# A change to a kernel

A Trainium2 kernel in raw Bass for eight cores. Each change is traced through the code before it is run; then its result is given, and at the end why.

## The inputs

From the reference program:

~~~python
kernel_name = 'mk_decoder_postln_d2_seqx_r8_7922b2'
~~~

The reference program's inputs, by name, type and shape, before any split over the cores:

~~~text
x: float32 [4, 256, 256]
itok_BxS_13_99985: int32 [4, 256]
ctx_2048: float32 [4, 256, 256]
pos_BxS2: int32 [4, 256]
itok_BxS_4096_4607: int32 [4, 256]
L0_attn_W_in: float32 [256, 1024]
L0_attn_conv_w: float32 [512, 1, 3]
L0_attn_conv_b: float32 [512]
L0_attn_W_x: float32 [512, 160]
L0_attn_W_dt: float32 [128, 512]
L0_attn_b_dt: float32 [512]
L0_attn_A_log: float32 [512, 16]
L0_attn_D: float32 [512]
L0_attn_W_out: float32 [512, 256]
L0_ffn_in_gamma: float32 [256]
L0_ffn_in_beta: float32 [256]
L0_ffn_agg_w: float32 [256, 256]
L0_ffn_agg_b: float32 [256]
L0_ffn_pn_gamma: float32 [256]
L0_ffn_pn_beta: float32 [256]
L0_ffn_d1_w: float32 [256, 1024]
L0_ffn_d1_b: float32 [1024]
L0_ffn_d2_w: float32 [1024, 256]
L0_ffn_d2_b: float32 [256]
L0_ffn_bc_w: float32 [256, 256]
L0_ffn_bc_b: float32 [256]
L0_ffn_gate_w: float32 [256, 256]
L0_ffn_gate_b: float32 [256]
L0_ffn_out_gamma: float32 [256]
L0_ffn_out_beta: float32 [256]
L1_attn_in_proj_w: float32 [10304, 256]
L1_attn_conv_w: float32 [6144, 1, 4]
L1_attn_conv_b: float32 [6144]
L1_attn_dt_bias: float32 [64]
L1_attn_A_log: float32 [64]
L1_attn_D: float32 [64]
L1_attn_norm_w: float32 [4096]
L1_attn_out_proj_w: float32 [256, 4096]
L1_xattn_Wq: float32 [2048, 256]
L1_xattn_Wk: float32 [512, 256]
L1_xattn_Wv: float32 [512, 256]
L1_xattn_Wo: float32 [256, 2048]
L1_xattn_q_norm_w: float32 [128]
L1_xattn_k_norm_w: float32 [128]
L1_ffn_router_weight: float32 [8, 256]
L1_ffn_gate_up_proj: float32 [8, 352, 256]
L1_ffn_down_proj: float32 [8, 256, 176]
L1_ffn_sh_gate_w: float32 [704, 256]
L1_ffn_sh_up_w: float32 [704, 256]
L1_ffn_sh_down_w: float32 [256, 704]
L1_ffn_shared_gate_w: float32 [1, 256]
~~~

## The kernel

This version passes the check below. Parts that the changes do not touch are left out, as marked.

~~~python
from contextlib import ExitStack
import numpy as np
import concourse.bass as bass
from concourse import mybir
F32 = mybir.dt.float32
F32R = mybir.dt.float32r
BF16 = mybir.dt.bfloat16
I32 = mybir.dt.int32
U32 = mybir.dt.uint32
ALU = mybir.AluOpType
ACT = mybir.ActivationFunctionType
AX = mybir.AxisListType
P = 128
CORES = 8
BATCH, SEQ, DM = 4, 256, 256
PAIR = CORES // BATCH
TOK = SEQ
NT = TOK // P
KC = DM // P
LN_EPS = 1e-5
FF_EPS = 1e-6
MI, MS, MR = 512, 16, 128
MC = MI // P
SH, SP, SG, SK, CS = 64, 64, 8, 4, 32
# ... lines 25 to 47 left out
class Link:
    def __init__(self, eng, sem):
        self.eng, self.sem, self.n = eng, sem, 0
    def mark(self, ins):
        self.n = self.n + 1
        return ins.then_inc(self.sem, 1)
    def wait(self, but=0):
        self.eng.wait_ge(self.sem, self.n - but)
    def __call__(self, ins):
        self.mark(ins)
# ... lines 58 to 62 left out
def rsqrt_seed(v, link, out, half, sign=1):
# ... lines 64 to 67 left out
def rsqrt_on_vector(v, link, out, var, tmp, eps, scale=1.0):
    half, part = tmp
# ... lines 70 to 75 left out
def refine(v, link, root, minus_half, part):
    n = root.shape[-1]
    each = [slice(j, j + 1) for j in range(n)]
    link.wait()
    for c in each:
        link.mark(v.scalar_tensor_tensor(out=part[:, c], in0=root[:, c], scalar=minus_half[:, c], in1=root[:, c], op0=ALU.mult, op1=ALU.mult))
    for c in each:
        link.wait(but=n - 1)
        link.mark(v.scalar_tensor_tensor(out=root[:, c], in0=part[:, c], scalar=1.5, in1=root[:, c], op0=ALU.add, op1=ALU.mult))
    link.wait()
def rsqrt_of_half(v, link, out, half, part):
    n = out.shape[-1]
    each = [slice(j, j + 1) for j in range(n)]
    rsqrt_seed(v, link, out, half, sign=-1)
    for _ in range(NEWTON):
        for c in each:
            link.wait(but=n - 1)
            link.mark(v.scalar_tensor_tensor(out=part[:, c], in0=out[:, c], scalar=half[:, c], in1=out[:, c], op0=ALU.mult, op1=ALU.mult))
        for c in each:
            link.wait(but=n - 1)
            link.mark(v.scalar_tensor_tensor(out=out[:, c], in0=part[:, c], scalar=1.5, in1=out[:, c], op0=ALU.subtract, op1=ALU.mult))
    link.wait()
def rsqrt_wide(v, link, out, half, tmp):
    part, _ = tmp
# ... lines 100 to 102 left out
        link(v.scalar_tensor_tensor(out=part, in0=part, scalar=-1.0, in1=half, op0=ALU.mult, op1=ALU.mult))
        link(v.scalar_tensor_tensor(out=out, in0=part, scalar=1.5, in1=out, op0=ALU.add, op1=ALU.mult))
# ... lines 105 to 107 left out
        link(v.scalar_tensor_tensor(out=part, in0=half, scalar=-1.0, in1=out, op0=ALU.mult, op1=ALU.mult))
        link(v.tensor_tensor(part, part, out, ALU.mult))
        link(v.scalar_tensor_tensor(out=out, in0=part, scalar=1.5, in1=out, op0=ALU.add, op1=ALU.mult))
# ... lines 111 to 115 left out
class Tokens:
    def __init__(self, sb, name, n, parts):
        self.n = n
        self.tok = sb(name + "_tok", [P, n, DM])
        self.feat = sb(name + "_feat", [P, KC, n * P])
        if parts:
            self.hi, self.lo = sb(name + "_hi", [P, KC, n * P], F32R), sb(name + "_lo", [P, KC, n * P], F32R)
class Shared:
    def __init__(self, nc, ctx, out):
        sb = lambda name, shape, dt=F32: ctx.enter_context(nc.sbuf_tensor(name, shape, dt))
        self.nc, self.ctx, self.out = nc, ctx, out
        self.stored = self.sem("stored")
        self.all = Tokens(sb, "x", NT, parts=True)
# ... lines 129 to 133 left out
        self.thought_up, self.thought_down = ahead_thought_steps(self, self.thought_ctx)
# ... lines 135 to 138 left out
        self.ident = sb("ident", [P, P])
# ... lines 140 to 146 left out
        self.psum = ctx.enter_context(nc.psum_tensor("psum", [P, 8, 512], F32))
# ... lines 148 to 151 left out
    def keep_clock(self, pe, bank, products):
        for _ in range(products):
            pe.matmul(self.psum[:, bank, 0:P], self.ones[:, :], self.ones[:, :], start=True, stop=True)
    def tmp(self, n, parts=P):
        return [self.rs_tmp[0:parts, k, 0:n] for k in range(2)]
class PostNorm:
    def __init__(self, sh, tag, x, banks, order=(0, 1)):
        self.sh, self.x, self.banks, self.order = sh, x, banks, order[0:x.n]
        self.y_ready = sh.sem(f"{tag}_y_ready")
        self.link = sh.sem(f"{tag}_norm_link")
# ... lines 162 to 167 left out
        tok, sh = self.x.tok, self.sh
# ... lines 169 to 180 left out
    def split(self, v):
        for t in range(self.x.n):
            part = (slice(None), slice(None), slice(t * P, (t + 1) * P))
            v.wait_ge(self.x_feat_ready, t + 1)
            v.tensor_copy(self.x.hi[part], self.x.feat[part]).then_inc(self.hi_ready, 1)
            v.wait_ge(self.hi_ready, t + 1)
            v.tensor_tensor(self.x.lo[part], self.x.feat[part], self.x.hi[part], ALU.subtract).then_inc(self.lo_ready, 1)
    def vector(self, v, add=None, one_by_one=False):
        sh, tok, n = self.sh, self.x.tok, self.x.n
        link = Link(v, self.link)
# ... lines 191 to 193 left out
        else:
            for t in range(n):
                v.wait_ge(self.y_ready, t + 1)
                link.mark(add(t) if add else v.tensor_tensor(tok[:, t, :], tok[:, t, :], sh.psum[:, self.banks[t], 0:DM], ALU.add))
            for t in range(n):
                link.wait(but=n - 1)
                link.mark(v.bn_stats(sh.stats[:, t, :], tok[:, t, :]))
# ... lines 201 to 204 left out
        minus_half, part = sh.tmp(n)
        link.mark(minus_half_of(v, minus_half, sh.mean_var[:, 0:n, 1], LN_EPS))
# ... lines 207 to 216 left out
    def turn(self, pe, t):
        pe.wait_ge(self.normed, self.order.index(t) + 1)
        for c in range(KC):
            mm = pe.transpose(self.sh.psum[:, self.banks[t], c * P:(c + 1) * P],
                              self.x.tok[:, t, c * P:(c + 1) * P], self.sh.ident[:, :])
# ... lines 222 to 226 left out
    def scalar(self, act, then=None):
        self.root(act, slice(0, self.x.n), self.x.n)
# ... lines 229 to 232 left out
    def take(self, act, t):
        act.wait_ge(self.turned, self.order.index(t) + 1)
        act.activation(self.x.feat[:, :, t * P:(t + 1) * P],
                       self.sh.psum[:, self.banks[t], 0:DM].rearrange("p (c n) -> p c n", c=KC),
                       ACT.Copy).then_inc(self.x_feat_ready, 1)
def columns(table):
    at, out = 0, {}
    for name, n in table.items():
        out[name] = slice(at, at + n)
        at += n
    return out, at
# ... lines 244 to 250 stand in the diff
    with ExitStack() as ctx:
# ... lines 252 to 258 stand in the diff
        small = sb("m_small", [P, n_small])
        neg_a = sb("m_a", [P, MC, MS])
        diag_d = sb("m_diag_d", [P, MC, P])
        u, gate, dt, dtu, acc, soft = (sb("m_" + n, [P, MC, TOK]) for n in ("u", "gate", "dt", "dtu", "acc", "soft"))
        dt_in = sb("m_dt_in", [P, TOK])
# ... lines 264 to 270 stand in the diff
        x_loaded, small_loaded, wx_loaded, wdt_loaded, wz_loaded, wo_loaded = (s("m_" + n) for n in (
            "x_loaded", "small_loaded", "wx_loaded", "wdt_loaded", "wz_loaded", "wo_loaded"))
        w_loaded = [s(f"m_w_loaded{m}") for m in range(MC)]
        const_made, diag_made = s("m_const_made"), s("m_diag_made")
        proj_done, acc_made, conv_done, u_done, gate_mm, gate_done = (s("m_" + n) for n in (
# ... lines 276 to 282 stand in the diff
        decay_ready, drive_ready, scan_done, read_ready, summed = (s("m_" + n) for n in (
            "decay_ready", "drive_ready", "scan_done", "read_ready", "summed"))
        y_gated, v_link = s("m_y_gated"), s("m_v_link")
        eps_made = s("m_eps_made")
        resets_made, z_kept, c_mm = s("m_resets_made"), s("m_z_kept"), s("m_c_mm")
        c_far_loaded, far_ready = s("m_c_far_loaded"), s("m_far_ready")
        near = [n for n in range(MS) if n not in FAR]
        first_made, rest_made, second_made, third_made = (s("m_" + n) for n in (
            "first_made", "rest_made", "second_made", "third_made"))
        sh.kv_hi_made, ctx_hi_made, ctx_lo_made = (s("m_" + n) for n in ("kv_hi_made", "ctx_hi_made", "ctx_lo_made"))
# ... lines 293 to 295 left out
        norm = PostNorm(sh, "m", sh.all, banks=(0, 1))
        psum = sh.psum
        th, PARTED = sh.thought, 4
        masks = sh.masks
        cut = th.d1.n // PARTED
        HO = FH // P
        w_kv, kv_hi = (w[:, :, :, :].rearrange("p c g n -> p (c g n)") for w in [sh.attention.kv] + sh.attention.kv_parts[:1])
        def piece_at(q):
            i, j = divmod(q, PARTED)
            return (th.d1, th.d2)[i], slice(j * cut, (j + 1) * cut)
        def make_third(pool, q):
            w, piece = piece_at(q)
            pool.wait_ge(rest_made, q + 1)
            pool.wait_ge(second_made, q + 1)
            pool.tensor_tensor(w.parts[2][:, piece], w.rest[:, piece], w.parts[1][:, piece], ALU.subtract).then_inc(third_made, 1)
# ... lines 311 to 317 stand in the diff
        block = Programs()
        def drive_by(eng, n, row, part=slice(0, MC)):
            shape = [P, part.stop - part.start, TOK]
            return eng.tensor_tensor(drive[:, n % SLOTS, part, :], dtu[:, part, :], row.unsqueeze(1).broadcast_to(shape), ALU.mult)
# ... lines 322 to 339 stand in the diff
            for i, (n, end) in enumerate(zip(PIECES, PIECES[1:])):
# ... lines 341 to 347 stand in the diff
            sp.dma_start(w_out[:, :, :], io["m_w_out"]).then_inc(wo_loaded, 16)
            sp.dma_start(sh.all.tok[:, :, :], io["x_tok"]).then_inc(wo_loaded, 16)
            sh.experts.load(sp, io)
            sh.attention.load(sp, io)
            sh.thought.load(sp, io)
        @block.gpsimd
        def _(pool):
            pool.memset(sh.ones[:, :], 1.0).then_inc(const_made, 1)
            pool.memset(sh.ident[:, :], 0.0).then_inc(const_made, 1)
# ... lines 357 to 359 left out
            pool.affine_select(out=sh.ident[:, :], in_=sh.ident[:, :], compare_op=ALU.not_equal, fill=1.0,
                               base=0, pattern=[[-1, P]], channel_multiplier=1).then_inc(const_made, 1)
            def take_first(q):
                w, piece = piece_at(q)
                pool.wait_ge(first_made, q + 1)
                if q >= PARTED:
                    pool.wait_ge(sums_made, 2 * (q - PARTED + 1))
                pool.tensor_tensor(w.rest[:, piece], w.rest[:, piece], w.parts[0][:, piece], ALU.subtract).then_inc(rest_made, 1)
            def read_far_out(n):
                j = FAR.index(n)
                pool.wait_ge(scan_done, n + 1)
                if j == 0:
                    pool.wait_ge(c_far_loaded, 16 * len(FAR))
                else:
                    pool.wait_ge(summed, FAR[j - 1] + 1)
                pool.tensor_tensor(read_far[:, :, :], state[:, n % SLOTS, :, :], c_far(j).unsqueeze(1).broadcast_to([P, MC, TOK]),
# ... lines 376 to 382 stand in the diff
                if n - 2 in FAR:
                    read_far_out(n - 2)
                elif n in TAKEN:
                    take_first(TAKEN.index(n))
            for q in range(PARTED):
                make_third(pool, q)
            for q in range(PARTED, 2 * PARTED):
                take_first(q)
        def split_late(pool):
# ... lines 392 to 394 left out
            for q in range(PARTED, 2 * PARTED):
                make_third(pool, q)
            pool.wait_ge(ctx_hi_made, 1)
            pool.tensor_tensor(lo[:, :, :], sh.ctx_own[:, :, :], hi[:, :, :], ALU.subtract).then_inc(ctx_lo_made, 1)
            pool.wait_ge(third_made, 2 * PARTED)
            pool.wait_ge(ctx_lo_made, 1)
        sh.split_late, sh.wait_thirds = split_late, lambda eng: eng.wait_ge(third_made, 2 * PARTED)
        @block.tensor
# ... lines 403 to 409 stand in the diff
                mm = pe.matmul(psum[:, C + k % 2, 0:TOK], sh.ident[0:2 * MS, MS + n:MS + n + 1].broadcast_to([2 * MS, P]), bc[:, :],
                               start=True, stop=True)
                mm.then_inc(c_mm, 1)
            pe.wait_ge(const_made, 1)
            sh.keep_clock(pe, Y, 8)
            pe.wait_ge(x_loaded, 16)
            for m in range(MC):
                pe.wait_ge(w_loaded[m], 16)
                project(m, psum[:, m, 0:TOK]).then_inc(proj_done, 1)
            pe.wait_ge(wx_loaded, 16)
            for k in range(MC):
                pe.wait_ge(u_done, k + 1)
                for rows, bank, done in ((slice(0, MR), DT_IN, dt_in_mm), (slice(MR, MR + 2 * MS), BC, bc_mm)):
                    mm = pe.matmul(psum[0:rows.stop - rows.start, bank, 0:TOK], w_x[:, k, rows], u[:, k, :],
                                   start=k == 0, stop=k == MC - 1)
                    if k == MC - 1:
                        mm.then_inc(done, 1)
            pe.wait_ge(dt_in_ready, 1)
            pe.wait_ge(wdt_loaded, 16)
            for m in range(MC):
# ... lines 430 to 436 stand in the diff
                pe.matmul(half_bank(Y, m), diag_d[:, m, :], u[:, m, :], start=m % 2 == 0, stop=False, skip_group_check=True)
            pe.wait_ge(wz_loaded, 16)
            for m in range(MC):
                mm = project(MC + m, half_bank(Z, m))
                if m % 2:
# ... lines 442 to 445 left out
            for n in range(MS):
# ... lines 447 to 449 left out
                for h, part in enumerate(HALVES):
                    if n == MS - 1:
# ... lines 452 to 454 left out
                    src = read_far[:, part, :] if far else read[:, near.index(n) % 2, part, :]
                    mm = pe.matmul(psum[:, Y + h, :], sh.ident[:, :], src.rearrange("p m n -> p (m n)"),
                                   start=False, stop=n == MS - 1, skip_group_check=True)
                    if n == MS - 1:
# ... lines 459 to 464 left out
            def output(k, t):
                return pe.matmul(psum[:, t, 0:DM], gate[:, k, t * P:(t + 1) * P], w_out[:, k, :], start=k == 0, stop=k == MC - 1)
            pe.wait_ge(y_gated, 1)
            for k in range(MC // 2):
# ... lines 469 to 471 left out
            for t in range(NT):
                for k in range(MC // 2, MC):
# ... lines 474 to 476 left out
            pe.wait_ge(third_made, PARTED)
# ... lines 478 to 481 left out
        def _(act):
            sh.bring_in(act, ACT.Silu)
            act.wait_ge(small_loaded, 16)
            def step(m, exists):
                if exists(0):
                    act.wait_ge(proj_done, m + 1)
                    act.activation(acc[:, m, :], psum[:, m, 0:TOK], ACT.Identity, bias=small[:, col["conv_b"]][:, m:m + 1],
                                   scale=small[:, col["conv_w"]][:, 3 * m + 1:3 * m + 2]).then_inc(acc_made, 1)
                if exists(1):
                    act.wait_ge(conv_done, m)
                    act.activation(u[:, m - 1, :], acc[:, m - 1, :], ACT.Silu).then_inc(u_done, 1)
            pipeline(MC, step, 1)
# ... lines 494 to 498 left out
            for h, part in enumerate(HALVES):
# ... lines 500 to 509 left out
            def make_second(q):
                w, piece = piece_at(q)
                act.wait_ge(rest_made, q + 1)
                act.activation(w.parts[1][:, piece], w.rest[:, piece], ACT.Copy).then_inc(second_made, 1)
            for n in range(MS):
                if n == 1:
                    act.wait_ge(first_driven, 1)
                if n >= 2:
                    act.wait_ge(scan_done, n - 1)
                for m in range(MC):
                    if n == 0 and m % (MC // 2) == 0:
                        act.wait_ge(dt_ready, m // (MC // 2) + 1)
                    a = act.activation(half_bank(decay_bank(n), m)[:, 1:TOK], dt[:, m, 1:TOK], ACT.Exp, scale=neg_a[:, m, n:n + 1])
                a.then_inc(decay_ready, 1)
                if n == 0:
# ... lines 525 to 536 stand in the diff
                    act.activation(soft[:, c % MC, :], th.d2_w[:, c, :], ACT.Identity, accum_out=th.d2_mean[:, c:c + 1]).then_inc(sums_made, 1)
                if SECOND_FROM <= n < SECOND_FROM + PARTED:
                    make_second(n - SECOND_FROM)
            act.wait_ge(z_kept, 2)
            sh.bring_in(act, ACT.Silu)
            for part in HALVES:
                act.activation(gate[:, part, :], gate[:, part, :], ACT.Silu).then_inc(gate_done, 1)
            for q in range(PARTED, 2 * PARTED):
# ... lines 545 to 551 left out
        def _(v):
# ... lines 553 to 555 left out
            for m in range(MC):
                v.wait_ge(acc_made, m + 1)
                a, x = acc[:, m, :], psum[:, m, 0:TOK]
# ... lines 559 to 566 left out
            v.tensor_copy(dt_in[:, :], psum[:, DT_IN, 0:TOK]).then_inc(dt_in_ready, 1)
            v.wait_ge(bc_mm, 1)
            v.tensor_copy(bc[:, :], psum[0:2 * MS, BC, 0:TOK]).then_inc(bc_ready, 1)
            v.wait_ge(const_made, 3)
            for m in range(MC):
# ... lines 572 to 577 stand in the diff
            v.wait_ge(dt_positive, MC)
            v.memset(psum[:, DECAY:DECAY + 2, 0:2 * TOK:TOK], 0.0).then_inc(resets_made, 1)
            for h, part in enumerate(HALVES):
                v.wait_ge(log_done, h + 1)
                v.tensor_tensor(dt[:, part, :], dt[:, part, :], soft[:, part, :], ALU.add).then_inc(dt_ready, 1)
                v.wait_ge(dt_ready, h + 1)
# ... lines 584 to 591 stand in the diff
            def scan(n):
                v.wait_ge(decay_ready, n + 1)
                if n >= 1:
                    v.wait_ge(drive_ready, n)
                if n - SLOTS in FAR:
# ... lines 597 to 602 left out
            def read_out(n):
# ... lines 604 to 608 left out
                for tiles in [slice(0, MC)] if n < MS - 1 else HALVES:
                    shape = [P, tiles.stop - tiles.start, TOK]
                    v.tensor_tensor(read[:, k % 2, tiles, :], state[:, n % SLOTS, tiles, :],
                                    psum[:, C + k % 2, 0:TOK].unsqueeze(1).broadcast_to(shape), ALU.mult).then_inc(read_ready, 1)
            for n in range(MS + 1):
                if n < MS:
# ... lines 615 to 618 left out
            for h, part in enumerate(HALVES):
                v.wait_ge(gate_done, h + 1)
                v.wait_ge(y_summed, h + 1)
                v.tensor_tensor(gate[:, part, :], gate[:, part, :], psum[:, Y + h, :].rearrange("p (m n) -> p m n", m=MC // 2),
# ... lines 623 to 629 left out
        sh.came = norm
# ... lines 631 to 641 left out
class Rope:
# ... lines 643 to 655 left out
    def angles(self, v, link):
# ... lines 657 to 661 left out
        link(v.tensor_tensor(arg[:, :, :], pos_f[:, :].unsqueeze(2).broadcast_to(shape),
                             self.rows[:, 0, :].unsqueeze(1).broadcast_to(shape), ALU.mult))
# ... lines 664 to 671 left out
        link(v.scalar_tensor_tensor(out=rem[:, :, :], in0=self.cyc[:, :, :], scalar=-(PI_1, PI_2, PI_3)[part],
                                    in1=(rem if part else self.arg)[:, :, :], op0=ALU.mult, op1=ALU.add))
# ... lines 674 to 684 left out
    def tables(self, pool):
        pool.wait_ge(self.minus_made, 1)
        for source, cosine in ((self.rem, False), (self.arg, True)):
            pool.wait_ge(self.looked_up, 1 + cosine)
            for which, (c_tab, s_tab) in enumerate((self.q, self.k)):
                w = self.rows[:, 1 + 2 * which:3 + 2 * which, :]
                for half in range(2):
                    row = w[:, half, :] if cosine else (w[:, 0, :] if half else self.minus[:, which, :])
                    tab = (c_tab if cosine else s_tab)[:, :, half, :]
                    src = source[:, 0:KT, :] if which else source[:, KT:NTAB, :]
                    pool.tensor_tensor(tab, src, row.unsqueeze(1).broadcast_to(src.shape), ALU.mult).then_inc(self.made, 1)
# ... lines 696 to 699 left out
class Ahead:
    STAGES = ("positions", "ids", "thought_small", "thought_up", "thought_down", "experts", "thought", "attention_split", "ssd_d", "ssd", "attention", "moe")
    def __init__(self, sh, stage, ctx, side=None):
# ... lines 703 to 710 left out
    def load(self, sp, io):
        for t, source, spread in self.loads:
            src = across(io[source]) if spread else io[source]
            sp.dma_start(t[tuple(slice(None) for _ in t.shape)], src).then_inc(self.loaded, 16)
# ... lines 715 to 727 left out
class Masks:
    def __init__(self, sh):
        self.group = sh.ids
    def compare(self, v, link):
# ... lines 732 to 734 left out
        link.mark(v.tensor_scalar(mask[:, 0, :], ids[:, :], float(per_expert), None, ALU.is_lt))
        for e in range(1, NEX):
            link.mark(v.tensor_scalar(at_least[:, e - 1, :], ids[:, :], float(per_expert * e), None, ALU.is_ge))
# ... lines 738 to 743 left out
def ahead_thought_steps(sh, ctx):
    up, down = Ahead(sh, "thought_up", ctx, side="right"), Ahead(sh, "thought_down", ctx, side="right")
    up.col, n_small = columns(FF_COLS)
    sh.thought_small = Ahead(sh, "thought_small", ctx, side="right")
# ... lines 748 to 752 left out
    sh.ctx_feat, sh.ctx_own = w.tile("ctx_feat", [P, KC, BATCH, SEQ]), w.tile("ctx_own", [P, KC, SEQ])
# ... lines 754 to 766 left out
def ahead_ssd(sh, ctx):
# ... lines 768 to 773 left out
    w.ident = sh.ident
# ... lines 775 to 777 left out
def ahead_thought(sh, ctx):
    w, up, down = Ahead(sh, "thought", ctx, side="right"), sh.thought_up, sh.thought_down
# ... lines 780 to 801 left out
def triples(psum, bank, n):
    return psum[:, bank, 0:3 * n].rearrange("p (m three) -> p m three", three=3)
def column_product(pe, out, w, column, n_out, n_in):
    for m in range(n_out):
        for k in range(n_in):
            for i, part in enumerate(w.tiles):
# ... lines 808 to 813 left out
        mm = pe.matmul(out, ones[:, :], src[:, c:c + 1], start=c == 0, stop=c == n - 1)
    return mm
def split_column(v, link, full, parts, rest):
    link.mark(v.tensor_tensor(rest, full, parts[:, :, 0], ALU.subtract))
    link(v.tensor_tensor(parts[:, :, 1], full, parts[:, :, 0], ALU.subtract))
    return v.tensor_tensor(parts[:, :, 2], rest, parts[:, :, 1], ALU.subtract)
def stage_token_experts(nc, sh, io):
    FC = SEQ // P
    sh.attention_late = ahead_attention(sh, sh.ctx)
    sh.half_ident = sh.ctx.enter_context(nc.sbuf_tensor("half_ident", [P, PAIR, P], F32))
    sh.ssd_ctx = ExitStack()
    sh.ssd = ahead_ssd(sh, sh.ssd_ctx)
    with ExitStack() as ctx:
        def sb(name, shape, dt=F32):
            return ctx.enter_context(nc.sbuf_tensor(name, shape, dt))
# ... lines 829 to 838 left out
        norm = PostNorm(sh, "e", sh.all, banks=(6, 7), order=(1, 0))
        psum, ctxw = sh.psum, sh.ctx_feat
# ... lines 841 to 844 left out
        def _(sp):
            came.wait_feat(sp)
            for group in (sh.ssd.first, sh.ssd, sh.attention_late):
                group.load(sp, io)
        @block.gpsimd
        def _(pool):
# ... lines 851 to 854 left out
            pool.tensor_tensor(sh.half_ident[:, :, :], sh.ident[:, :].unsqueeze(1).broadcast_to(shape),
                               sh.half[:, :].unsqueeze(2).broadcast_to(shape), ALU.mult).then_inc(sh.half_ident_made, 1)
# ... lines 857 to 859 left out
        def _(pe):
            sh.experts.wait(pe)
            for j, (e, f) in enumerate(steps):
# ... lines 863 to 878 left out
        def _(act):
# ... lines 880 to 886 left out
            norm.root(act, slice(last, last + 1), 1)
            norm.take(act, last)
        @block.vector
        def _(v):
            link, n_link = Link(v, v_link), Link(v, norm.link)
            rope = sh.rope
            wide = lambda e: mask[:, e, :].unsqueeze(1).broadcast_to([P, KC, TOK])
            came.wait_feat(v)
            for e in range(NEX):
                v.tensor_tensor(x_own[:, e, :, :], sh.all.feat[:, :, :], wide(e), ALU.mult).then_inc(own_ready, 1)
# ... lines 897 to 908 left out
            link.mark(v.scalar_tensor_tensor(out=th.d2_bias[:, :], in0=total.broadcast_to([P, KC]), scalar=-1.0 / DM,
                                             in1=th.small[:, th.col["d2_b"]], op0=ALU.mult, op1=ALU.add))
            link.mark(v.tensor_scalar(th.d2_bias_mean[:, :], total, 1.0 / DM, None, ALU.mult))
# ... lines 912 to 917 left out
            n_link.mark(minus_half_of(v, minus_half, sh.mean_var[:, last, 1:2], LN_EPS))
# ... lines 919 to 922 left out
        sh.came = norm
        return block
def stage_thought(nc, sh, io):
    HC = FH // P
    with sh.thought_ctx as ctx:
        def sb(name, shape, dt=F32):
            return ctx.enter_context(nc.sbuf_tensor(name, shape, dt))
        a, x, came = sh.thought, sh.all, sh.came
# ... lines 931 to 956 left out
        psum = sh.psum
        last = x.feat[:, :, SEQ - 1]
# ... lines 959 to 963 left out
        def _(pe):
            sums = lambda out, src: sum_over_partitions(pe, out, sh.ones, src)
            def add_beta(part):
                t, out = part % NT, psum[:, X_BETA, part % NT * DM:(part % NT + 1) * DM]
                if part < NT:
                    pe.matmul(out, sh.ident[:, :], x.tok[:, t, :], start=t == 0, stop=False, skip_group_check=True)
# ... lines 970 to 972 left out
            def beside(n):
# ... lines 974 to 976 left out
                elif k < KC:
                    pe.matmul(gate(t), x.feat[:, k, t * P:(t + 1) * P], a.gate_w[:, k, :], start=k == 0, stop=False)
# ... lines 979 to 1011 left out
            for k in range(KC):
                mm = pe.matmul(psum[:, BC, 0:DM], thought[:, k:k + 1].broadcast_to([P, P]), a.bc_w[:, k, :],
# ... lines 1014 to 1045 left out
        def _(v):
            link = Link(v, v_link)
            vec = lambda name: small[:, col[name]]
            minus_mean = lambda out, src: v.scalar_tensor_tensor(out=out, in0=total.broadcast_to([P, KC]), scalar=-1.0 / DM,
# ... lines 1050 to 1077 left out
            link.mark(v.tensor_scalar(mean[:, :], total, 1.0 / DM, None, ALU.mult))
            link(minus_mean(cen[:, :], thought[:, :]))
            for i in range(K_STEPS):
                squares()
                link.mark(v.tensor_tensor(u[:, :], cen[:, :], vec("pn_g"), ALU.mult))
                link(v.tensor_tensor(u_parts[:, :, 0], cen[:, :], vec("pn_g"), ALU.mult))
                split_column(v, link, u[:, :], u_parts, u_rest[:, :]).then_inc(u_ready, 1)
                link.mark(v.tensor_tensor(biased[:, :], cen[:, :], a.d2_bias[:, :], ALU.add))
                link.mark(v.tensor_tensor(mean[:, :], mean[:, :], a.d2_bias_mean[:, :], ALU.add))
# ... lines 1087 to 1129 left out
        sh.came = norm
# ... lines 1131 to 1139 left out
def read_kv(act, sh, bank, sq, first, g, val, done):
# ... lines 1141 to 1143 left out
    act.activation(val[:, g, :, :], kv_tiles(sh, bank)[:, :, HD:2 * HD], ACT.Copy).then_inc(done, 1)
# ... lines 1145 to 1147 left out
        self.sh, self.sq = sh, scratch.rearrange("p (g t n) -> p g t n", g=KVH, t=NT)
        self.mm, self.read = sh.sem("a_ctx_mm"), sh.sem("a_ctx_read")
# ... lines 1150 to 1170 left out
RING_IN, RING_OUT = 2, 3
WHOLE_STEPS = 6
def ssd_constants(pool, k, tri, const):
# ... lines 1174 to 1186 left out
    for c in range(QUAD):
        own = slice(c * CS, (c + 1) * CS)
        pool.wait_ge(const, 7 + 2 * c)
        pool.tensor_copy(k.eye_c[own, :], k.ident[own, own]).then_inc(const, 1)
# ... lines 1191 to 1193 left out
def stage_ssd(nc, sh, io):
    with sh.ssd_ctx as ctx:
        def sb(name, shape, dt=F32):
            return ctx.enter_context(nc.sbuf_tensor(name, shape, dt))
        x, k = sh.all, sh.ssd
        F2 = 2 * P
        w_in, w_out = sb("s_ring_in", [P, 2, RING_IN, KC * F2]), sb("s_ring_out", [P, RING_OUT, 2, DM])
# ... lines 1201 to 1204 left out
        bc, score = sb("s_bc", [P, 2, 2, TOK]), sb("s_score", [P, 2, NT, CS])
        acc, gate, yg, sq = (sb("s_" + n, [P, 2, 2, TOK]) for n in ("acc", "gate", "yg", "sq"))
# ... lines 1207 to 1235 left out
        psum = sh.psum
        X0, Z, HT, Y0, OUT, BC = 0, 2, 3, 4, 6, 7
        bank = lambda b: psum[:, b, :].rearrange("p (a n) -> p a n", a=2)
# ... lines 1239 to 1246 left out
        def make_w_lo(eng, i, which):
            parts = in_parts(i, which)
            eng.wait_ge(w_hi_made[which], i - WHOLE_STEPS + 1)
            eng.tensor_tensor(parts[:, 1], w_in[:, which, i % RING_IN], parts[:, 0], ALU.subtract).then_inc(w_lo_made[which], 1)
# ... lines 1251 to 1258 left out
        def _(sp):
            def load_in(i, which):
                if i >= NPAIR:
                    return
                q, last = i % RING_IN, i - RING_IN
                if is_split(last):
                    sp.wait_ge(w_lo_made[which], last - WHOLE_STEPS + 1)
                elif last >= 0:
                    sp.wait_ge((x_mm, z_mm)[which], last + 1)
                sp.dma_start(w_in[:, which, q], io["s_w_in"][i][:, which * KC * F2:(which + 1) * KC * F2]).then_inc(in_loaded[which][q], 16)
            def load_out(i):
                if i >= RING_OUT:
                    sp.wait_ge(out_mm, i - RING_OUT + 1)
                sp.dma_start(w_out[:, i % RING_OUT, :, :].rearrange("p a n -> p (a n)"), io["s_w_out"][i]).then_inc(out_loaded[i % RING_OUT], 16)
# ... lines 1273 to 1448 left out
        def _(act):
# ... lines 1450 to 1465 left out
            def bc_silu(r):
                act.wait_ge(bc_conv, r + 1)
                act.activation(flat(bc[:, r % 2]), flat(bc[:, r % 2]), ACT.Silu).then_inc(bc_done, 1)
# ... lines 1469 to 1472 left out
            def make_w_hi(i, which):
# ... lines 1474 to 1478 left out
                act.activation(in_parts(i, which)[:, 0], w_in[:, which, q], ACT.Copy).then_inc(w_hi_made[which], 1)
            def step(i, exists):
# ... lines 1481 to 1505 left out
                if exists(0):
                    act.wait_ge(conv, i + 1)
                    act.activation(flat(acc[:, i % 2]), flat(acc[:, i % 2]), ACT.Silu).then_inc(u_done, 1)
# ... lines 1509 to 1521 left out
            act.activation(whole(x.hi), whole(x.feat), ACT.Copy).then_inc(x_hi_made, 1)
# ... lines 1523 to 1545 left out
        def _(pool):
            link = Link(pool, p_link)
            def spread_d(c):
                part = slice(c * SH // QUAD, (c + 1) * SH // QUAD)
                shape = [P, SH // QUAD, CS]
                pool.tensor_tensor(k.d_eye[:, part, :], k.d[:, part].unsqueeze(2).broadcast_to(shape),
                                   k.eye_c[:, :].unsqueeze(1).broadcast_to(shape), ALU.mult).then_inc(d_spread, 1)
# ... lines 1553 to 1609 left out
        def _(v):
            link = Link(v, v_link)
            def convolve(dst, b, rows, done):
                for back in range(1, SK):
                    for f, row in enumerate(rows):
                        if back > 1:
                            link.wait(but=1)
                        ins = v.scalar_tensor_tensor(out=dst[:, f, back:SEQ], in0=bank(b)[:, f, 0:SEQ - back],
# ... lines 1618 to 1672 left out
            v.tensor_tensor(whole(x.lo), whole(x.feat), whole(x.hi), ALU.subtract).then_inc(x_lo_made, 1)
# ... lines 1674 to 1695 left out
            norm.vector(v, add=lambda t: v.scalar_tensor_tensor(
                out=x.tok[:, t, :], in0=bank(OUT)[:, t, :], scalar=rs[:, t:t + 1], in1=x.tok[:, t, :], op0=ALU.mult, op1=ALU.add))
        sh.came = norm
        return block
def stage_attention(nc, sh, io):
    sh.moe = ahead_moe(sh, sh.ctx)
    with ExitStack() as ctx:
        def sb(name, shape, dt=F32):
            return ctx.enter_context(nc.sbuf_tensor(name, shape, dt))
        (k_cos, k_sin), (q_cos, q_sin) = sh.rope.k, sh.rope.q
        x, own = sh.all, sh.own
        w_q, w_o = sh.attention_late.w_q, sh.attention_late.w_o
        NORMS = (0, 1), (1, 2), (2, KVH)
# ... lines 1709 to 1728 left out
        psum = sh.psum
# ... lines 1730 to 1740 left out
        def _(sp):
            came.wait_feat(sp)
            sh.moe.load(sp, io)
        @block.gpsimd
        def _(pool):
# ... lines 1746 to 1752 left out
            def norm_keys(g, b):
# ... lines 1754 to 1756 left out
                pool.tensor_tensor(flat, flat, rs[:, g, 0:KT].unsqueeze(2).broadcast_to([P, KT, HD]), ALU.mult).then_inc(k_rot_done, 1)
# ... lines 1758 to 1768 left out
        def _(pe):
# ... lines 1770 to 1773 left out
            def project_q(g):
                if g >= 2:
                    pe.wait_ge(q_parts, g - 1)
                for c in range(KC):
                    mm = pe.matmul(q_bank(g), own.feat[:, c, :], w_q[:, c, g, :], start=c == 0, stop=c == KC - 1)
                mm.then_inc(q_mm, 1)
            def turn_queries(g):
# ... lines 1781 to 1785 left out
                for h in range(REP):
                    mm = pe.transpose(psum[:, Q_TURN, h * P:(h + 1) * P], q_rot[:, g, h].rearrange("p a n -> p (a n)"), sh.ident[:, :])
                mm.then_inc(qt_mm, 1)
            def turn_keys(g):
# ... lines 1790 to 1792 left out
                for t in range(KT):
                    mm = pe.transpose(psum[:, K_TURN, t * P:(t + 1) * P], k_rot[:, g, t].rearrange("p a n -> p (a n)"), sh.ident[:, :])
# ... lines 1795 to 1803 left out
            def turn_probs(n):
# ... lines 1805 to 1809 left out
                for c in range(KT):
                    mm = pe.transpose(psum[:, TURN, c * P:(c + 1) * P], prob[:, n % 2, c * P:(c + 1) * P], sh.ident[:, :])
# ... lines 1812 to 1862 left out
        def _(act):
# ... lines 1864 to 1906 left out
            act.activation(own.feat[:, :, :].rearrange("p c n -> p (c n)"), psum[:, OWN, 0:KC * P], ACT.Copy).then_inc(own_ready, 1)
# ... lines 1908 to 1936 left out
        def _(v):
# ... lines 1938 to 1942 left out
            def rotate(rot, t2, src, cos, sin, done):
                src = src.rearrange("p t (a n) -> p t a n", a=2)
                link.mark(v.tensor_tensor(rot, src, cos, ALU.mult))
                link.mark(v.tensor_tensor(t2[:, :, 0, :], src[:, :, 1, :], sin[:, :, 0, :], ALU.mult))
                v.tensor_tensor(t2[:, :, 1, :], src[:, :, 0, :], sin[:, :, 1, :], ALU.mult).then_inc(done, 1)
            def rotate_keys(g, bank, tiles, done):
                rotate(k_rot[:, g, tiles], k_t2[:, g, tiles], kv_tiles(sh, bank)[:, :, 0:HD], k_cos[:, tiles], k_sin[:, tiles], done)
            def rotate_ctx(g):
                v.wait_ge(sh.context.read, g + 1)
                rotate_keys(g, CTX + g, slice(0, NT), ctx_parts_done)
            def rotate_x(g):
                v.wait_ge(x_read, g + 1)
                rotate_keys(g, X + g % 2, slice(NT, KT), k_parts)
            def rotate_q(g):
# ... lines 1957 to 1960 left out
                rotate(q_rot[:, g], q_t2[:, g % 2], q_bank(g).rearrange("p (h n) -> p h n", h=REP),
                       q_cos[:, :, :, :].broadcast_to(heads), q_sin[:, :, :, :].broadcast_to(heads), q_parts)
            def factors(b):
                first, end = NORMS[b]
                g = slice(first, end)
                flat = lambda t: t[:, g, :].rearrange("p g n -> p (g n)")
                if end <= 2:
# ... lines 1968 to 1970 left out
                    v.wait_ge(rooted, end)
# ... lines 1972 to 1977 left out
                rsqrt_wide(v, link, flat(rs), flat(ms), sh.tmp((end - first) * NS))
# ... lines 1979 to 1986 left out
            def maxima(n, g, h):
# ... lines 1988 to 1990 left out
                p = slice(n % 2, n % 2 + 1)
# ... lines 1992 to 1995 left out
            def invert_total(n):
                v.wait_ge(exp_done, n + 1)
                p = slice(n % 2, n % 2 + 1)
# ... lines 1999 to 2027 left out
        sh.came = norm
# ... lines 2029 to 2033 left out
def stage_moe(nc, sh, io):
    with ExitStack() as ctx:
        def sb(name, shape, dt=F32):
            return ctx.enter_context(nc.sbuf_tensor(name, shape, dt))
# ... lines 2038 to 2057 left out
        psum = sh.psum
# ... lines 2059 to 2071 left out
        def _(pe):
            sh.moe.wait(pe)
            came.wait_feat(pe)
            for c in range(KC):
                mm = pe.matmul(psum[:, ROUTE, 0:NE + 1], x.feat[:, c, :], w_r[:, c, :], start=c == 0, stop=c == KC - 1)
            mm.then_inc(r_mm, 1)
            def step(e, exists):
                if exists(0):
                    if exists(RING):
                        pe.wait_ge(hid_done, e - RING + 1)
                    for c in range(KC):
                        mm = pe.matmul(psum[:, GU + e % RING, 0:2 * IM], x.feat[:, c, :], w_gu[:, e, c, :], start=c == 0, stop=c == KC - 1)
# ... lines 2084 to 2088 left out
            def turn(e):
# ... lines 2090 to 2092 left out
                for c in range(IC):
                    mm = pe.transpose(psum[0:IP, TURN + e % 2, c * P:(c + 1) * P], hid[:, e % 2, c * IP:(c + 1) * IP], sh.ident[:, :])
# ... lines 2095 to 2103 left out
        def _(act):
# ... lines 2105 to 2107 left out
            act.activation(share[:, NE:NV], minus_gate[:, 0:1].broadcast_to([P, NSH]), ACT.Exp).then_inc(r_act, 1)
# ... lines 2109 to 2124 left out
            norm.root(act, slice(0, 1), 1)
        @block.vector
        def _(v):
# ... lines 2128 to 2144 left out
            for n, out in enumerate((share[:, 0:NE], hit[:, :])):
# ... lines 2146 to 2164 left out
def run_group(nc, group, sh, io):
    before = nc.snapshot_sems()
    sh.came = None
    programs = [stage(nc, sh, io) for stage in group]
# ... lines 2169 to 2191 left out
def build(nc, io, out):
    with ExitStack() as ctx:
        sh = Shared(nc, ctx, out)
        for group in GROUPS:
            run_group(nc, group, sh, io)
def chunked(a):
# ... lines 2198 to 2204 stand in the diff
    per = lambda a: chunked(a.reshape(a.shape[0], -1)).reshape(P, -1)
    g["m_small"] = np.concatenate([per(i["L0_attn_" + n]) for n in ("conv_w", "conv_b", "b_dt", "A_log", "D")], axis=1)
    g["ctx_feat"] = i["ctx_2048"].transpose(2, 0, 1).reshape(KC, P, BATCH, SEQ).transpose(1, 0, 2, 3)
    ff = lambda n: i["L0_ffn_" + n]
    g["f_small"] = np.concatenate([per(ff(n)) for n in (
        "in_gamma", "in_beta", "pn_gamma", "pn_beta", "agg_b", "d1_b", "d2_b")], axis=1)
    g["f_rows"] = np.stack([ff("bc_b"), ff("gate_b"), ff("out_beta")])[None]
    for n in ("agg_w", "d1_w", "d2_w", "bc_w", "gate_w"):
        g["f_" + n] = chunked(ff(n))
    g["f_out_g"] = ff("out_gamma").reshape(1, DM)
    by_group = np.arange(SH).reshape(HR, SG).T.reshape(-1)
    feats = (by_group[:, None] * SP + np.arange(SP)).reshape(-1)
    sd = lambda n: i["L1_attn_" + n]
    w_z, w_x, w_bc, w_dt = np.split(sd("in_proj_w"), [SI, 2 * SI, 2 * SI + NB * P], axis=0)
    tiles = lambda a, n: a.T.reshape(KC, P, -1, n).transpose(2, 1, 0, 3)
    g["s_w_in"] = np.stack([tiles(w_x[feats], 2 * P), tiles(w_z[feats], 2 * P)], axis=2).reshape(NPAIR, P, 2 * KC * 2 * P)
    g["s_w_bc"] = tiles(w_bc, P).transpose(1, 0, 2, 3)
    g["s_w_dt"] = chunked(w_dt[by_group].T)
    g["s_head"] = np.stack([sd("dt_bias"), sd("A_log")], axis=1)[by_group]
    conv = np.concatenate([sd("conv_w")[:, 0, :], sd("conv_b")[:, None]], axis=1)
    g["s_conv"] = chunked(np.concatenate([conv[:SI][feats], conv[SI:]], axis=0))
    g["s_norm_w"] = per(sd("norm_w")[feats])
    g["s_d"] = sd("D")[by_group].reshape(1, SH)
    g["s_w_out"] = sd("out_proj_w").T[feats].reshape(NPAIR, 2, P, DM).transpose(0, 2, 1, 3).reshape(NPAIR, P, 2 * DM)
    freq = (1.0 / np.float32(10000.0) ** (np.arange(0, HD, 2, dtype=np.float32) / HD)).astype(np.float32)
    g["r_rows"] = np.concatenate([freq, i["L1_xattn_q_norm_w"], i["L1_xattn_k_norm_w"]]).reshape(1, 5 * ROPE)
    xa = lambda n: chunked(i["L1_xattn_" + n].T)
    g["a_w_kv"] = np.concatenate([xa("Wk").reshape(P, KC, KVH, HD), xa("Wv").reshape(P, KC, KVH, HD)], axis=3)
    g["a_w_q"] = xa("Wq").reshape(P, KC, KVH, REP * HD)
    g["a_w_o"] = xa("Wo")
    rows = np.concatenate([i["L1_ffn_router_weight"], i["L1_ffn_shared_gate_w"]], axis=0)
    g["x_w_r"] = chunked(rows.T)
    shared = lambda n: i["L1_ffn_" + n].reshape(NSH, IM, DM)
    gu = np.concatenate([i["L1_ffn_gate_up_proj"],
                         np.concatenate([shared("sh_gate_w"), shared("sh_up_w")], axis=1)], axis=0)
    g["x_w_gu"] = gu.transpose(0, 2, 1).reshape(NV, KC, P, 2 * IM).transpose(2, 0, 1, 3)
    dn = np.concatenate([i["L1_ffn_down_proj"], i["L1_ffn_sh_down_w"].reshape(DM, NSH, IM).transpose(1, 0, 2)], axis=0)
    g["x_w_dn"] = dn.transpose(0, 2, 1).reshape(NV, IC, IP, DM).transpose(2, 0, 1, 3)
    return {name: np.ascontiguousarray(a) for name, a in g.items()}
def lay_out_core(i, core):
    b, half = divmod(core, PAIR)
    own = slice(half * P, (half + 1) * P)
    g = {}
    x = i["x"][b]
    g["x_tok"], g["x_feat"] = chunked(x), chunked(x.T)
    g["token_ids"] = i["itok_BxS_13_99985"][b:b + 1]
    g["ctx_own"] = chunked(i["ctx_2048"][b].T)
    g["half"] = np.eye(PAIR, dtype=np.float32)[half:half + 1]
    pos = i["itok_BxS_4096_4607"][b]
    g["r_pos"] = np.concatenate([i["pos_BxS2"][b], pos, pos[own]]).reshape(NTAB, P).T
    return {name: np.ascontiguousarray(a) for name, a in g.items()}
def kernel(**inputs):
# ... lines 2257 to 2262 left out
    io = {n[3:]: nc.dram_tensor(n, a.shape, mybir.dt.from_np(a.dtype), kind="ExternalInput").ap() for n, a in in_maps[0].items()}
    out = nc.dram_tensor("out", (P, DM), F32, kind="ExternalOutput").ap()
    build(nc, io, out)
    results = run_bass_kernel_spmd(nc, in_maps, core_ids=list(range(CORES))).results
    return np.stack([r["out"] for r in results]).reshape(BATCH, SEQ, DM)
~~~

## The check

Each version is built for the chip and then run in the instruction-level simulator with its race detector on. The run must end, and the outputs must be finite and agree with the reference within bounds. A version can fail by a data race, a semaphore race, a deadlock, NaN or inf, wrong values, a read of memory that it has not written, or a refusal by the build. The simulator fills memory that was never written with NaN and refuses most reads of bytes that still belong to an earlier tile.

## Change 1, to the kernel above

~~~diff
--- before.py
+++ after.py
@@ -244,7 +244,7 @@
 def across(ap):
     return ap.partition_broadcast(P).rearrange("p a n -> p (a n)")
 SM_COLS = dict(conv_w=MC * 3, conv_b=MC, b_dt=MC, a_log=MC * MS, d=MC)
-PIECES = (1, 4, 8, 12, 16)
+PIECES = (2, 4, 8, 12, 16)
 FAR = (4, 7, 10)
 SLOTS = 3
 def stage_mamba(nc, sh, io):
@@ -252,7 +252,7 @@
         def sb(name, shape, dt=F32):
             return ctx.enter_context(nc.sbuf_tensor(name, shape, dt))
         col, n_small = columns(SM_COLS)
-        w_in = sb("m_w_in", [P, KC, 2 * MI])
+        w_in = sb("m_w_in", [P, 2 * MC, KC, P])
         w_x = sb("m_w_x", [P, MC, MR + 2 * MS])
         w_dt = sb("m_w_dt", [P, MI])
         w_out = sb("m_w_out", [P, MC, DM])
@@ -264,7 +264,7 @@
         bc = sb("m_bc", [2 * MS, TOK])
         drive, state = (sb("m_" + n, [P, SLOTS, MC, TOK]) for n in ("drive", "state"))
         read = sb("m_read", [P, 2, MC, TOK])
-        read_far, c_far = acc, lambda j: w_in[:, j // 2, j % 2 * TOK:(j % 2 + 1) * TOK]
+        read_far, c_far = acc, lambda j: w_in[:, j].rearrange("p k n -> p (k n)")
         b_all = sb("m_b_all", [P, MS, TOK])
         bc_dram = nc.dram_tensor("m_bc_dram", [2 * MS, TOK], F32, kind="Internal").ap()
         s = sh.sem
@@ -276,7 +276,7 @@
             "proj_done", "acc_made", "conv_done", "u_done", "gate_mm", "gate_done"))
         bc_mm, dt_in_mm, dt_in_ready, bc_ready, bc_stored = (s("m_" + n) for n in (
             "bc_mm", "dt_in_mm", "dt_in_ready", "bc_ready", "bc_stored"))
-        b_mm, first_driven = s("m_b_mm"), s("m_first_driven")
+        b_mm, b_kept, first_driven = s("m_b_mm"), s("m_b_kept"), s("m_first_driven")
         dt_mm, dt_positive, abs_made, log_done, dt_ready, dtu_ready = (s("m_" + n) for n in (
             "dt_mm", "dt_positive", "abs_made", "log_done", "dt_ready", "dtu_ready"))
         b_loaded = [s(f"m_b_loaded{i}") for i in range(len(PIECES) - 1)]
@@ -311,7 +311,7 @@
         SUMS_FROM, SECOND_FROM = 4, 8
         TAKEN = (4, 5, 7, 8)
         DECAY, Y, BC, DT_IN, Z, C = 0, MC, MC, MC + 1, MC + 2, MC + 2
-        first_b = psum[:, MC // 2, TOK:2 * TOK]
+        first_b = [psum[:, bank, TOK:2 * TOK] for bank in (MC // 2, MC // 2 + 1)]
         HALVES = [slice(0, MC // 2), slice(MC // 2, MC)]
         half_bank = lambda bank, m: psum[:, bank + m // 2, m % 2 * TOK:(m % 2 + 1) * TOK]
         decay_bank = lambda n: DECAY + 2 * (n % 2)
@@ -322,18 +322,17 @@
         @block.sync
         def _(sp):
             def load_in(m):
-                part = slice(m * P, (m + 1) * P)
-                sp.dma_start(w_in[:, :, part], io["m_w_in"][:, :, part]).then_inc(w_loaded[m], 16)
+                sp.dma_start(w_in[:, m], io["m_w_in"][:, m]).then_inc(w_loaded[m], 16)
             sp.dma_start(sh.all.feat[:, :, :], io["x_feat"]).then_inc(x_loaded, 16)
             load_in(0)
             sp.dma_start(small[:, :], io["m_small"]).then_inc(small_loaded, 16)
-            load_in(1)
+            for m in range(1, MC):
+                load_in(m)
             sp.dma_start(w_x[:, :, :], io["m_w_x"]).then_inc(wx_loaded, 16)
-            load_in(2)
-            load_in(3)
             sp.dma_start(w_dt[:, :], io["m_w_dt"]).then_inc(wdt_loaded, 16)
-            sp.dma_start(w_in[:, :, MI:2 * MI], io["m_w_in"][:, :, MI:2 * MI]).then_inc(wz_loaded, 16)
+            sp.dma_start(w_in[:, MC:2 * MC], io["m_w_in"][:, MC:2 * MC]).then_inc(wz_loaded, 16)
             sh.thought_small.load(sp, io)
+            sh.thought_up.load(sp, io)
             sp.wait_ge(bc_ready, 1)
             sp.dma_start(bc_dram, bc[:, :]).then_inc(bc_stored, 16)
             sp.wait_ge(bc_stored, 16)
@@ -341,7 +340,6 @@
                 sp.dma_start(b_all[:, n:end, :], bc_dram[n:end, :].partition_broadcast(P)).then_inc(b_loaded[i], 16)
             for j, n in enumerate(FAR):
                 sp.dma_start(c_far(j), bc_dram[MS + n, :].partition_broadcast(P)).then_inc(c_far_loaded, 16)
-            sh.thought_up.load(sp, io)
             sh.thought_down.load(sp, io)
             sh.ids.load(sp, io)
             sh.positions.load(sp, io)
@@ -376,7 +374,10 @@
                                    ALU.mult).then_inc(far_ready, 1)
             pool.wait_ge(dtu_ready, len(HALVES))
             for n in range(1, MS):
-                pool.wait_ge(b_loaded[sum(n >= end for end in PIECES[1:])], 16)
+                if n == 1:
+                    pool.wait_ge(b_kept, 1)
+                else:
+                    pool.wait_ge(b_loaded[sum(n >= end for end in PIECES[1:])], 16)
                 if n >= SLOTS:
                     pool.wait_ge(scan_done, n - SLOTS + 1)
                 drive_by(pool, n, b_all[:, n, :]).then_inc(drive_ready, 1)
@@ -403,7 +404,7 @@
         def _(pe):
             def project(m, out):
                 for k in range(KC):
-                    mm = pe.matmul(out, w_in[:, k, m * P:(m + 1) * P], sh.all.feat[:, k, :], start=k == 0, stop=k == KC - 1)
+                    mm = pe.matmul(out, w_in[:, m, k, :], sh.all.feat[:, k, :], start=k == 0, stop=k == KC - 1)
                 return mm
             def spread_c(k):
                 n = near[k]
@@ -430,7 +431,8 @@
                 if m == MC // 2:
                     pe.wait_ge(const_made, 3)
                     pe.wait_ge(bc_ready, 1)
-                    pe.matmul(first_b, sh.ident[0:2 * MS, 0:1].broadcast_to([2 * MS, P]), bc[:, :], start=True, stop=True).then_inc(b_mm, 1)
+                    for n, row in enumerate(first_b):
+                        pe.matmul(row, sh.ident[0:2 * MS, n:n + 1].broadcast_to([2 * MS, P]), bc[:, :], start=True, stop=True).then_inc(b_mm, 1)
                 pe.matmul(psum[:, m, 0:TOK], w_dt[:, m * P:(m + 1) * P], dt_in[:, :], start=True, stop=True).then_inc(dt_mm, 1)
             pe.wait_ge(diag_made, MC)
             for m in range(MC):
@@ -525,12 +527,12 @@
                     for h, part in enumerate(HALVES):
                         act.wait_ge(gate_mm, h + 1)
                         act.activation(gate[:, part, :].rearrange("p m n -> p (m n)"), psum[:, Z + h, :], ACT.Copy).then_inc(z_kept, 1)
-                if n == 2:
+                if n == 0:
                     sh.thought_up.wait(act)
                 if n == SUMS_FROM:
                     sh.thought_down.wait(act)
-                if 2 <= n < 2 + 2 * PARTED:
-                    w, piece = piece_at(n - 2)
+                if n < 2 * PARTED:
+                    w, piece = piece_at(n)
                     act.activation(w.parts[0][:, piece], w.rest[:, piece], ACT.Copy).then_inc(first_made, 1)
                 if SUMS_FROM <= n < SUMS_FROM + HO:
                     c = n - SUMS_FROM
@@ -572,6 +574,9 @@
                 v.tensor_scalar(diag_d[:, m, :], sh.ident[:, :], small[:, col["d"]][:, m:m + 1], None,
                                 ALU.mult).then_inc(diag_made, 1)
             for m in range(MC):
+                if m == MC // 2:
+                    v.wait_ge(b_mm, 2)
+                    v.tensor_copy(b_all[:, 1, :], first_b[1]).then_inc(b_kept, 1)
                 v.wait_ge(abs_made, m + 1)
                 v.tensor_scalar(dt[:, m, :], psum[:, m, 0:TOK], small[:, col["b_dt"]][:, m:m + 1], 0.0, ALU.add,
                                 ALU.max).then_inc(dt_positive, 1)
@@ -584,8 +589,9 @@
                 v.tensor_tensor(dtu[:, part, :], dt[:, part, :], u[:, part, :], ALU.mult).then_inc(dtu_ready, 1)
                 v.wait_ge(dtu_ready, h + 1)
                 v.wait_ge(b_mm, 1)
-                link.mark(drive_by(v, 0, first_b, part))
+                link.mark(drive_by(v, 0, first_b[0], part))
             link.wait()
+            v.wait_ge(b_kept, 1)
             v.memset(psum[:, decay_bank(1):decay_bank(1) + 2, 0:2 * TOK:TOK], 0.0).then_inc(first_driven, 1)
             v.wait_ge(first_driven, 1)
             flat = lambda tile, slot: tile[:, slot, :, :].rearrange("p m n -> p (m n)")
@@ -2198,7 +2204,7 @@
     return np.ascontiguousarray(a.reshape(-1, P, a.shape[-1]).transpose(1, 0, 2))
 def lay_out(i):
     g = {}
-    g["m_w_in"] = chunked(i["L0_attn_W_in"])
+    g["m_w_in"] = chunked(i["L0_attn_W_in"]).reshape(P, KC, 2 * MC, P).transpose(0, 2, 1, 3)
     g["m_w_x"] = chunked(i["L0_attn_W_x"])
     g["m_w_dt"] = i["L0_attn_W_dt"]
     g["m_w_out"] = chunked(i["L0_attn_W_out"])
~~~

### Trace

1. The hunks, in order.
- `PIECES` becomes `(2, 4, 8, 12, 16)`: the `b_all` DMAs start at row 2.
- `w_in` becomes `[P, 2 * MC, KC, P]` = [128, 8, 2, 128].
- `c_far(j)` becomes `w_in[:, j]` flattened.
- Semaphore `b_kept` is new.
- `first_b` becomes two PSUM rows: banks 2 and 3, columns 256:512.
- On `sp`: per-tile weight loads, the `w_x` load after them, `sh.thought_up.load` moved ahead of the `bc_ready` wait.
- On `pool`: n = 1 waits for `b_kept` instead of `b_loaded`.
- On `pe`: new `w_in` index; two spreading matmuls at m = 2, each incrementing `b_mm`.
- On `act`: `thought_up.wait` at n = 0; first-part copies at n = 0..7 instead of 2..9.
- On `v`: at m = 2, a copy of `first_b[1]` into `b_all[:, 1, :]`; `first_b[0]` for drive 0; a wait on `b_kept` before the second memset.
- On the host: `m_w_in` is reshaped and transposed.

2. The weight layout. `chunked` gives [128, 2, 1024]; `.reshape(P, KC, 2 * MC, P).transpose(0, 2, 1, 3)` gives [128, 8, 2, 128]. Element [p, m, k, c] is old [p, k, m*128 + c]. The matmul reads `w_in[:, m, k, :]`, the old slice `w_in[:, k, m*P:(m+1)*P]`. Z tiles use `project(MC + m, ...)`, indices 4..7, loaded by `w_in[:, MC:2 * MC]` under `wz_loaded`. Tiles 0..3 come from `load_in(0)` and `range(1, MC)`, each with its own `w_loaded[m]`. Size is 2048 fp32 per partition both ways. The layout closes, and no SBUF is added.

3. Does `c_far` overwrite live weights? j = 0, 1, 2 take tiles 0, 1, 2, 256 elements each. Those DMAs follow `sp.wait_ge(bc_stored, 16)`, which follows `bc_ready`, then `bc_mm`, then all four `u_done`, and so all four x projections. Z uses tiles 4..7. The reuse closes.

4. The pieces of `b_all`. n = 2 and 3: `sum(n >= end ...)` = 0, piece [2, 4). n = 4: index 1, piece [4, 8). n = 15: index 3, piece [12, 16). Row 1 comes from the Vector copy, and the pool waits for `b_kept` at 1 before `drive_by(pool, 1, ...)`. Row 0 is not read; drive 0 takes `first_b[0]`. The values are right: `sh.ident[0:32, n:n+1]` broadcast as stationary selects row n of `bc`. Nothing unwritten is read.

5. The earlier copies on `act`. Trip n = 0: `thought_up.wait`, then piece 0 of `d1`. Trip 3: piece 3 of `d1`. Trip 4: `n == SUMS_FROM` waits for `thought_down` before piece 4, the first `d2` piece. Trip 7: piece 7, the last. `first_made` reaches 8 as before. The pool's `take_first` waits on `first_made` and, for q >= 4, on `sums_made`; earlier firsts only help. `make_second` still runs at n = 8..11 behind `rest_made`. Could the n = 0 wait hang? `sp` issues `thought_up` before waiting for `bc_ready`, so nothing in `act` gates that load. It closes. The allocation inside `Ahead` is left out; no printed line shows overlap.

6. Is there a wait cycle around `b_mm`? PE at m = 2 needs `const_made` 3 and `bc_ready`, which Vector increments before its dt loop. Vector at m = 2 needs `b_mm` 2, which PE raises without waiting for the dt reads of m = 0 or 1. Those first two reads need dt products 0 and 1, already issued. No cycle. Drive 0's `b_mm >= 1` is raised by row 0's matmul, first in PE order.

7. PSUM contents. `first_b[1]` is bank 3, columns 256:512. The later product for m = 3 goes to `psum[:, m, 0:TOK]`, bank 3, columns 0:256, `start=True`. By the Trainium skill's PSUM page, that clears `has_written` bits over the bank but leaves unaddressed data alone. So the finite row survives and values are unaffected by the flag.

8. Bank access at that moment. PE's loop is fully printed:
   - m = 2: the two `first_b` matmuls (banks 2 and 3), then the dt product into bank 2.
   - m = 3: the dt product into bank 3.
   
   Between the second `.then_inc(b_mm, 1)` and the m = 3 product there is no wait on Vector. Vector's lines are `v.wait_ge(b_mm, 2)` and `v.tensor_copy(b_all[:, 1, :], first_b[1])`, a read of bank 3 on all 128 partitions. Is it ordered with PE's bank 3 write? Vector has at most waited for `abs_made` 2, which follows dt products 0 and 1, and for `b_mm` 2. Neither covers dt product 3. PE in turn never waits for `b_kept`; only the pool and Vector's later memset do. So the Vector read of bank 3 and the TensorE write of bank 3 are unordered in both directions, on all four quadrants.

9. Do disjoint columns save it? The PSUM page says that two engines on the same bank and quadrant collide even at disjoint columns, read or write, and that the guard must be by bank, not address. The columns do not help.

10. A second pair. `abs_made` for tile 3 marks work on dt product 3; the Scalar lines producing it are left out, so a bank 3 read there is probable but unprinted. Vector waits for `abs_made` 4 only in its m = 3 trip, after the copy, so such a read would also be unordered against the copy.

11. Was the old read exposed the same way? Drive 0 read old `first_b` in bank 2 only after `dtu_ready`, which follows `dt_ready`, which follows `v.wait_ge(dt_positive, MC)`, hence all four dt products. That read was ordered behind every PE write and Vector read of bank 2, and `first_driven` held back `act` from banks 2 and 3. The new `first_b[0]` read keeps that position. Only the early copy from bank 3 loses it.

12. The later memset writes columns 0 and 256 of banks 2 and 3. Column 256 is in both `first_b` rows; `link.wait()` covers drive 0 and `v.wait_ge(b_kept, 1)` covers the copy. That closes.

13. Weighing. Layout, pieces, wait counts and values all hold. The remaining fault is the Vector copy from bank 3 while TensorE may be writing dt product 3 into bank 3. The missing order is certain; real overlap depends on timing, and a pass remains possible if the detector looks only at bytes or at observed overlap. The forecast is a PSUM bank conflict reported as a data race.

Verdict before the run: it fails with a data race (chance of passing: 30 in 100).

### Result

The version failed with a data race.

~~~text
PsumBankConflict: PSUM bank conflict (core 0): DVE READ(psum) and the earlier PE WRITE(psum) both use PSUM bank 3, partitions 0-31, and nothing orders them: the earlier instruction is PE instruction #30 and engine DVE is only synchronized with PE instructions through #28.
Prior Instruction I-299 :  PE Matmult out=[dt.float32@psum_set+1536:[[4096, 128], [1, 256]]] in=[dt.float32@m_dt_in_set:[[256, 128], [1, 256]], dt.float32@m_w_dt_set+384:[[512, 128], [1, 128]]] start_tensor_calc=True stop_tensor_calc=True tile_size=(128, 128) tile_position=(0, 0)  update:S[m_dt_mm]++1
Current Instruction I-1256 : DVE TensorCopy wait:S[m_b_mm]>=2 out=[dt.float32@m_b_all_set+256:[[4096, 128], [1, 256]]] in=[dt.float32@psum_set+1792:[[4096, 128], [1, 256]]]  update:S[m_b_kept]++1
Prior Instruction Traceback:
  File
~~~

## Trying a fix

Step 8 found this: I-1256 is Vector's `first_b[1]` copy; I-299, PE #30, is dt product 3 (`psum_set+1536`, `m_dt_w`'s column 384 of `w_dt`). Vector knows PE only through #28. The traceback is cut. Copying after the loop's `abs_made` waits also orders step 10's likely Scalar read.

~~~diff
--- before.py
+++ after.py
@@ -575,10 +575,9 @@
                                 ALU.mult).then_inc(diag_made, 1)
             for m in range(MC):
-                if m == MC // 2:
-                    v.wait_ge(b_mm, 2)
-                    v.tensor_copy(b_all[:, 1, :], first_b[1]).then_inc(b_kept, 1)
                 v.wait_ge(abs_made, m + 1)
                 v.tensor_scalar(dt[:, m, :], psum[:, m, 0:TOK], small[:, col["b_dt"]][:, m:m + 1], 0.0, ALU.add,
                                 ALU.max).then_inc(dt_positive, 1)
+            v.wait_ge(b_mm, 2)
+            v.tensor_copy(b_all[:, 1, :], first_b[1]).then_inc(b_kept, 1)
             v.wait_ge(dt_positive, MC)
             v.memset(psum[:, DECAY:DECAY + 2, 0:2 * TOK:TOK], 0.0).then_inc(resets_made, 1)
~~~

The copy now follows Vector's own read of dt product 3 from bank 3, which needs `abs_made` 4 and so sits behind that product. Scalar's decay writes to banks 2 and 3 still wait for `first_driven`, behind `b_kept`. Counts are unchanged, and both `b_mm` increments come before product 3, so no wait cycle appears. What remains is a fault hidden in left-out lines, such as the earlier thought copies or another Scalar access to bank 3. Chance of passing: 82 in 100.

The patched version passed the check.

The pass confirms that ordering the bank 3 copy behind `abs_made` 4 cures the fault; the order from dt product 3 to that count rests on left-out Scalar lines. The patched version was not run on a chip. The cause's `m_dt_w` should read "m_w_dt_set+384". A PE wait for `b_kept` before product 3 was another place to mend.

## Why change 1 failed

The deciding rule comes from the message and from the Trainium skill's PSUM page: two engines on one bank and quadrant collide even at disjoint columns, so the guard goes by bank. Before the change, no printed line read bank 3's upper columns at this point, and Vector's read of bank 3 in the dt loop stood behind `v.wait_ge(abs_made, m + 1)`.

A run on a chip can go wrong: the PSUM page measured `PSUM_COLLISION` and wrong read data when TensorE writes overlap Vector reads in one bank and quadrant. Whether the overlap occurs on a given run depends on timing.

The trace in hindsight. The forecast was right. Step 8 decided it, by finding nothing that orders the copy against the m = 3 product; step 9 ruled out the disjoint columns. The result settles the doubt in step 13: for two engines on one PSUM bank and quadrant, the detector goes by bank and by missing order, not by shared bytes. Step 10 rested on left-out Scalar lines, and the message neither confirms nor denies that second pair. Step 5 left the allocation inside `Ahead` open because its lines are left out; the pass is consistent with no overlap there.

To carry over. When a PSUM access is added in the unused half of a bank, list every access, read or write, earlier or later, by another engine to the same bank and quadrant, and find the wait that orders each one, whatever columns it uses.
